# A change to a kernel

A Trainium2 kernel in raw Bass. Each change is traced through the code before it is run; then its result is given, and at the end why.

## The inputs

From the reference program:

~~~python
kernel_name = 'mk_flamingo_gated_d4_seqx_r8_579d6e'
~~~

The reference program's inputs, by name, type and shape:

~~~text
x: float32 [4, 256, 128]
ctx_1024: float32 [4, 64, 128]
mask_Bx1x1xS2_ff0: float32 [4, 1, 1, 64]
mask_SxS_bc0: bool [256, 256]
g_xattn: float32 [4]
g_ffn: float32 [4]
L0_xattn_query_kernel: float32 [16, 128, 64]
L0_xattn_key_kernel: float32 [16, 128, 64]
L0_xattn_value_kernel: float32 [16, 128, 64]
L0_xattn_projection_kernel: float32 [16, 64, 128]
L0_xattn_projection_bias: float32 [128]
L0_ffn_W1: float32 [512, 128]
L0_ffn_b1: float32 [512]
L0_ffn_W2: float32 [128, 512]
L0_ffn_b2: float32 [128]
L0_ffn_scale: float32 []
L1_xattn_WQ: float32 [128, 1024]
L1_xattn_bQ: float32 [1024]
L1_xattn_WK: float32 [128, 1024]
L1_xattn_bK: float32 [1024]
L1_xattn_WV: float32 [128, 1024]
L1_xattn_bV: float32 [1024]
L1_xattn_WO: float32 [1024, 128]
L1_xattn_bO: float32 [128]
L1_ffn_expert_tokens: float32 [8, 128]
L1_ffn_W1: float32 [8, 128, 512]
L1_ffn_b1: float32 [8, 512]
L1_ffn_W2: float32 [8, 512, 512]
L1_ffn_b2: float32 [8, 512]
L1_ffn_W3: float32 [8, 512, 128]
L1_ffn_b3: float32 [8, 128]
L2_xattn_Wq: float32 [128, 128]
L2_xattn_bq: float32 [128]
L2_xattn_Wk: float32 [128, 128]
L2_xattn_bk: float32 [128]
L2_xattn_Wv: float32 [128, 128]
L2_xattn_bv: float32 [128]
L2_ffn_gate_w: float32 [8, 128]
L2_ffn_gate_up_proj: float32 [8, 1024, 128]
L2_ffn_down_proj: float32 [8, 128, 512]
L3_xattn_Wq: float32 [128, 128]
L3_xattn_Wk: float32 [128, 128]
L3_xattn_Wv: float32 [128, 128]
L3_xattn_hist_W: float32 [128, 256]
L3_xattn_hist_b: float32 [256]
L3_xattn_hist_ln_g: float32 [256]
L3_xattn_hist_ln_b: float32 [256]
L3_xattn_ctx_W1: float32 [256, 64]
L3_xattn_ctx_b1: float32 [64]
L3_xattn_ctx_W2: float32 [64, 1]
L3_xattn_ctx_b2: float32 [1]
L3_xattn_kg_W1: float32 [256, 128]
L3_xattn_kg_b1: float32 [128]
L3_xattn_kg_ln_g: float32 [128]
L3_xattn_kg_ln_b: float32 [128]
L3_xattn_kg_W2: float32 [128, 144]
L3_xattn_kg_b2: float32 [144]
L3_xattn_proj_W: float32 [128, 128]
L3_xattn_proj_b: float32 [128]
L3_ffn_router_w: float32 [8, 128]
L3_ffn_gate_w: float32 [8, 128, 256]
L3_ffn_up_w: float32 [8, 128, 256]
L3_ffn_down_w: float32 [8, 256, 128]
~~~

## The kernel

This version passes the check below. Parts that the changes do not touch are left out, as marked.

~~~python
import numpy as np
import concourse.bass as bass
from concourse import mybir
from contextlib import ExitStack, nullcontext
F32 = mybir.dt.float32
BF16 = mybir.dt.bfloat16
I32 = mybir.dt.int32
U32 = mybir.dt.uint32
U8 = mybir.dt.uint8
ALU = mybir.AluOpType
ACT = mybir.ActivationFunctionType
AX = mybir.AxisListType.X
P = 128
B, S, D = 4, 256, 128
T = B * S
NT = T // P
C = 64
# ... lines 18 to 20 left out
        self.sem, self.n, self.top, self.mark = sem, 0, None, 0
    def add(self, instruction, by=1):
# ... lines 23 to 35 left out
    current = None
# ... lines 37 to 39 left out
        Together.current = self
        self.opened = self.block.__enter__()
    def __exit__(self, *error):
        Together.current = None
# ... lines 44 to 46 left out
class Scope:
# ... lines 48 to 66 left out
    def sb(self, name, shape, dtype=F32):
        return self.stack.enter_context(self.nc.sbuf_tensor(f"{self.name}_{name}", shape, dtype))
    def psum(self, name, shape, dtype=F32):
        return self.stack.enter_context(self.nc.psum_tensor(f"{self.name}_{name}", shape, dtype))
# ... lines 71 to 123 left out
def head_operands(nc, a, keep, name, weights, biases, scale, scores_rhs, values_rhs, score_bias, out_bias,
                  out_bias_rows, load_ahead=None):
    pairs = 8
    with Scope(nc, name) as s:
        wq, wk, wv = (s.sb(n, [P, pairs * P]) for n in ("wq", "wk", "wv"))
        wo = s.sb("wo", [P, pairs, D])
        wq_t = s.sb("wq_t", [P, 2, P])
        k_t = s.sb("k_t", [P, 2, B * C])
        v_diag = s.sb("v_diag", [P, 2, B, 2, C])
        bias_rows = s.sb("bias_rows", [3 * pairs, P])
        bias = s.sb("bias", [P, 3 * pairs])
        ps = s.psum("ps", [P, 8, 512])
        names = ["loaded", "bias_loaded", "bias_turned", "bias_kept", "wq_turned", "wq_kept", "kv_made", "k_kept",
                 "v_kept", "scores_made", "scores_kept", "bias_done", "values_made",
                 "values_kept", "diag_zeroed", "out_bias_loaded"]
        sem = {n: s.sem(n) for n in names}
        loads = 4
        with s.block() as block:
            @block.sync
            def _(sp):
                for to, w in zip((wq, wk, wv), weights[:3]):
                    if len(w.shape) == 3:
                        sp.dma_start(to[:].rearrange("i (h o) -> i h o", o=C),
# ... lines 147 to 149 left out
                wo_rows = weights[3].rearrange("h o n -> (h o) n") if len(weights[3].shape) == 3 else weights[3]
                sp.dma_start(wo[:], wo_rows.rearrange("(p r) n -> r p n", r=P)).then_inc(sem["loaded"], 16)
                if biases:
                    for n, v in enumerate(biases):
                        sp.dma_start(bias_rows[n * pairs:(n + 1) * pairs, :],
                                     v.rearrange("(p r) -> p r", r=P)).then_inc(sem["bias_loaded"], 16)
                sp.dma_start(out_bias_rows[:], row(out_bias).to_broadcast([P, D])).then_inc(sem["out_bias_loaded"], 16)
# ... lines 157 to 164 left out
            def _(pe):
                def project(p):
                    u, cols = p % 2, slice(p * P, (p + 1) * P)
                    if p >= 2:
                        pe.wait_ge(sem["wq_kept"], p - 1)
                        pe.wait_ge(sem["k_kept"], p - 1)
                        pe.wait_ge(sem["v_kept"], 2 * (p - 1))
                    pe.transpose(ps[:, 2 + u, 0:P], wq[:, cols], keep.identity[:]).then_inc(sem["wq_turned"], 1)
                    pe.matmul(ps[:, u, 0:256], wk[:, cols], keep.ctx_t[:], start=True, stop=True)
                    pe.matmul(ps[:, u, 256:512], wv[:, cols], keep.ctx_t[:], start=True, stop=True)\
                        .then_inc(sem["kv_made"], 1)
                def fold(p):
                    u = p % 2
                    pe.wait_ge(sem["wq_kept"], p + 1)
                    pe.wait_ge(sem["k_kept"], p + 1)
# ... lines 180 to 183 left out
                    for e in range(2):
                        rows = slice(e * C, (e + 1) * C)
                        mm = pe.matmul(ps[:, 4 + e, 0:256], wq_t[rows, u, :], k_t[rows, u, :], start=True, stop=True)
                        if biases:
                            mm = pe.matmul(ps[:, 4 + e, 256:512], bias[rows, p:p + 1].to_broadcast([C, P]),
                                           k_t[rows, u, :], start=True, stop=True)
                        mm.then_inc(sem["scores_made"], 1)
                    pe.wait_ge(sem["v_kept"], 2 * (p + 1))
# ... lines 192 to 199 left out
                if biases:
                    pe.wait_ge(sem["bias_loaded"], 48)
                    pe.transpose(ps[:, 7, 0:3 * pairs], bias_rows[:], keep.identity[0:3 * pairs, 0:3 * pairs])\
# ... lines 203 to 205 left out
                for p in range(pairs):
                    if p + 1 < pairs:
# ... lines 208 to 210 left out
            def _(act):
# ... lines 212 to 217 left out
                for p in range(pairs):
                    if p + 1 < pairs:
                        keep_wq(p + 1)
                    act.wait_ge(sem["scores_made"], 2 * (p + 1))
                    act.activation(scores_rhs[:, :, p * P:(p + 1) * P].rearrange("i b (e k) -> i e b k", e=2),
                                   ps[:, 4:6, 0:256].rearrange("i e (b k) -> i e b k", b=B), ACT.Copy, scale=scale)\
                        .then_inc(sem["scores_kept"], 1)
                    if biases:
                        act.activation(score_bias[:, :, p * P:(p + 1) * P].rearrange("i b (e k) -> i e b k", e=2),
# ... lines 227 to 229 left out
            def _(dve):
                if biases:
                    dve.wait_ge(sem["bias_turned"], 1)
                    dve.tensor_copy(bias[:], ps[:, 7, 0:3 * pairs]).then_inc(sem["bias_kept"], 1)
                    dve.wait_ge(sem["bias_kept"], 1)
                def keep_kv(p):
# ... lines 236 to 239 left out
                    bk = bias[:, pairs + p:pairs + p + 1] if biases else 0.0
                    dve.tensor_scalar(k_t[:, u, :], ps[:, u, 0:256], bk, None, ALU.add).then_inc(sem["k_kept"], 1)
                    if p >= 2:
                        dve.wait_ge(sem["values_made"], p - 1)
                    for e in range(2):
                        rows = slice(e * C, (e + 1) * C)
                        bv = bias[rows, 2 * pairs + p:2 * pairs + p + 1] if biases else 0.0
                        dve.tensor_scalar(v_diag[rows, u, :, e, :],
                                          ps[rows, u, 256:512].rearrange("r (b k) -> r b k", b=B), bv, None, ALU.add)\
                            .then_inc(sem["v_kept"], 1)
                dve.wait_ge(sem["diag_zeroed"], 1)
                keep_kv(0)
                for p in range(pairs):
                    if p + 1 < pairs:
                        keep_kv(p + 1)
                    dve.wait_ge(sem["values_made"], p + 1)
                    dve.tensor_copy(values_rhs[:, :, p, :], ps[:, 6 + p % 2, :].rearrange("r (b n) -> r b n", b=B))\
                        .then_inc(sem["values_kept"], 1)
def cross_attention(nc, a, keep, name, scores_rhs, values_rhs, score_bias, out_bias_rows, gate, query=None,
                    query_scale=1.0):
    heads, pairs = 16, 8
    width = values_rhs.shape[3]
    own_columns = width < D
    with Scope(nc, name) as s:
# ... lines 264 to 270 left out
        e = s.sb("e", [P, 2, heads, C])
        probs_t = s.sb("probs_t", [P, 2, pairs, P])
        top = s.sb("top", [P, 2, heads])
        total = s.sb("total", [P, 2, heads])
        inverse = s.sb("inverse", [P, 2, heads])
        change = s.sb("change", [P, 2, D])
        ps_scores = s.psum("ps_scores", [P, 2, heads, C])
        ps_turned = s.psum("ps_turned", [P, 2, 4, P])
        ps_out = s.psum("ps_out", [P, 512])
        ps_xn = s.psum("ps_xn", [P, 512])
        names = ["stats_made", "moments_made", "var_ready", "rstd_ready", "xn_ready", "xn_turned",
                 "xn_kept", "q_made", "q_kept", "scores_made", "top_found", "biased", "centred", "exp_done", "total_made",
                 "inverse_made", "probs_ready", "probs_turned", "probs_kept", "out_made", "change_made", "x_done"]
        sem = {n: s.sem(n) for n in names}
        with s.block() as block:
            @block.gpsimd
            def _(pool):
                pool.wait_ge(sem["var_ready"], 1)
                pool.tensor_tensor(rstd[:], var_eps[:], keep.neg_half[:, 0:NT], ALU.pow).then_inc(sem["rstd_ready"], 1)
                def normalise(t, u):
# ... lines 291 to 299 stand in the diff
                    pe.wait_ge(sem["xn_ready"], t + 1)
                    if not first:
                        pe.wait_ge(sem["xn_kept"], t)
                    if query and not first:
                        pe.wait_ge(sem["q_kept"], t)
                    pe.transpose(ps_xn[:, 0:P], xn[:, u, :], keep.identity[:]).then_inc(sem["xn_turned"], 1)
# ... lines 306 to 309 left out
                def scores(t, u, b, first=False):
                    pe.wait_ge(sem["q_kept" if query else "xn_kept"], t + 1)
                    if not first:
                        pe.wait_ge(sem["centred"], t - 1)
                    for half in range(2):
                        mm = pe.matmul(ps_scores[:, u, 8 * half:8 * half + 8, :].rearrange("p h k -> p (h k)"),
                                       q_t[:, u, :], scores_rhs[:, b, 512 * half:512 * half + 512],
# ... lines 317 to 323 stand in the diff
                        for p in range(4 * half, 4 * half + 4):
                            mm = pe.transpose(ps_turned[:, half, p % 4, :],
                                              e[:, u, 2 * p:2 * p + 2, :].rearrange("p h k -> p (h k)"),
                                              keep.identity[:])
                        mm.then_inc(sem["probs_turned"], 1)
                def output(t, u, b, first=False):
                    if not first:
                        pe.wait_ge(sem["change_made"], t)
                    for p in range(pairs):
                        if p % 4 == 0:
                            pe.wait_ge(sem["probs_kept"], 2 * t + 1 + p // 4)
                        to = ps_out[:, p * width:(p + 1) * width] if own_columns else ps_out[:, 0:D]
                        mm = pe.matmul(to, probs_t[:, u, p, :], values_rhs[:, b, p, :],
                                       start=own_columns or p == 0, stop=own_columns or p == pairs - 1)
# ... lines 338 to 351 left out
                with pe.Fori(1, NT // 2 - 1) as i:
# ... lines 353 to 355 left out
            def _(act):
                def keep_xn(t, u, first=False):
# ... lines 358 to 361 left out
                    if query:
# ... lines 363 to 365 left out
                        act.activation(q_t[:, u, :], ps_xn[:, P:2 * P], ACT.Identity, bias=query[1],
                                       scale=query_scale)\
                            .then_inc(sem["q_kept"], 1)
                def exp(t, u):
                    act.wait_ge(sem["centred"], t + 1)
                    act.activation(e[:, u], e[:, u], ACT.Exp).then_inc(sem["exp_done"], 1)
# ... lines 372 to 390 left out
                with act.Fori(1, NT // 2 - 1) as i:
# ... lines 392 to 394 left out
            def _(dve):
# ... lines 396 to 403 left out
                def normalise(t, u, first=False):
                    if not first:
                        dve.wait_ge(sem["xn_turned"], t - 1)
                    dve.tensor_scalar(xn[:, u, :], keep.x[:, bass.ds(t, 1), :].rearrange("p a d -> p (a d)"),
                                      moments[:, bass.ds(t, 1), 0:1].rearrange("p a d -> p (a d)"),
                                      rstd[:, bass.ds(t, 1)], ALU.subtract, ALU.mult).then_inc(sem["xn_ready"], 1)
                def centre(t, u, b, first=False):
                    dve.wait_ge(sem["scores_made"], t + 1)
                    if not first:
# ... lines 413 to 421 stand in the diff
                    dve.wait_ge(sem["top_found"], t + 1)
# ... lines 423 to 428 stand in the diff
                    if not first:
                        dve.wait_ge(sem["probs_ready"], t - 1)
# ... lines 431 to 437 stand in the diff
                    dve.scalar_tensor_tensor(out=xt, in0=change[:, u, :], scalar=gate, in1=xt, op0=ALU.mult,
                                             op1=ALU.add).then_inc(sem["x_done"], 1)
                normalise(0, 0, True)
                normalise(1, 1, True)
                for t in range(2):
                    centre(t, t, 0, t == 0)
                    normalise(t + 2, t)
                    sums(t, t, t == 0)
                def step(i, last):
                    for u in range(2):
                        t = 2 * i + u
                        centre(t, u, i)
                        if not last:
                            normalise(t + 2, u)
                        update(t - 2, u)
                        sums(t, u)
                with dve.Fori(1, NT // 2 - 1) as i:
# ... lines 455 to 462 left out
    def __init__(self, nc, s, name, before=0):
        self.before, self.gathers_before = before, [16 * before * ((TILES + 1) // 2), 16 * before * (TILES // 2)]
# ... lines 465 to 470 left out
def route(nc, keep, name, routes, router, gate, weighted):
    with Scope(nc, name) as s:
# ... lines 473 to 478 left out
        before = s.sb("before", [P, P])
# ... lines 480 to 494 left out
        base = s.sb("base", [P, EXPERTS])
        names = ["router_loaded", "router_turned", "router_kept", "logits_made", "logits_kept", "chosen_ready",
                 "counted", "steps", "gap_ready", "exp_done", "tokens_stored", "order_ready", "order_made",
                 "tables_set", "cut"]
        sem = {n: s.sem(n) for n in names}
        with s.block() as block:
# ... lines 501 to 542 left out
            def _(act):
# ... lines 544 to 546 left out
                if weighted:
                    act.wait_ge(sem["gap_ready"], 1)
                    act.activation(grown[:], gap[:], ACT.Exp).then_inc(sem["exp_done"], 1)
            @block.vector
            def _(dve):
# ... lines 552 to 572 left out
                if weighted:
                    dve.wait_ge(sem["exp_done"], 1)
                    then(dve.tensor_scalar(denominator[:], grown[:], 1.0, None, ALU.add))
                    then(dve.reciprocal(gap[:], denominator[:]))
# ... lines 577 to 630 left out
def pairs_of_tiles(engine, first, last, step):
    pairs = (last - first + 1) // 2
    with engine.Fori(0, pairs) as i:
        for u in range(2):
            step(first + 2 * i + u, (first + u) % 2)
    for j in range(first + 2 * pairs, last + 1):
# ... lines 637 to 656 left out
def gelu_experts(nc, keep, name, routes, w1, w2, w3, b1, b2, b3):
    hidden = w1.shape[2]
    chunks = hidden // P
    with Scope(nc, name) as s:
# ... lines 661 to 668 left out
        sem = {n: s.sem(n) for n in names}
        sem["stored"] = [s.sem("stored0"), s.sem("stored1")]
        with s.block() as block:
# ... lines 672 to 678 left out
            def _(pe):
# ... lines 680 to 744 left out
                with pe.Fori(1, (TILES - 3) // 2) as i:
# ... lines 746 to 757 left out
            def _(act):
                def gelu(j, u, rows_turned, read, source, to, bias, done, first):
# ... lines 760 to 763 left out
                    for c in range(chunks):
                        act.activation(to[:, u, c, :], source[:, c * P:(c + 1) * P], ACT.Gelu,
                                       bias=bias[:, bass.ds(e * chunks + c, 1)]).then_inc(done, 1)
# ... lines 767 to 778 left out
                with act.Fori(0, (TILES - 3) // 2) as i:
# ... lines 780 to 783 left out
            def _(dve):
# ... lines 785 to 821 left out
                with dve.Fori(1, (TILES - 3) // 2) as i:
# ... lines 823 to 830 left out
def gated_experts(nc, keep, name, routes, w_in, w_out):
    width = w_in.shape[2] // 2
    chunks = width // P
    banks = 2 * width // 512
    with Scope(nc, name) as s:
        slots, slots_t = s.sb("slots", [P, 2, D]), s.sb("slots_t", [P, 2, P])
        gated, gated_t = s.sb("gated", [P, 2, width]), s.sb("gated_t", [P, 2, chunks, P])
# ... lines 838 to 842 left out
        sem = {n: s.sem(n) for n in names}
        sem["stored"] = [s.sem("stored0"), s.sem("stored1")]
        flat_in = ps_in[:].rearrange("p b n -> p (b n)")
        def gate_part(u):
            return flat_in[:, 0:width] if banks == 2 else flat_in[:, 512 * u:512 * u + width]
        def up_part(u):
            return flat_in[:, width:2 * width] if banks == 2 else flat_in[:, 512 * u + width:512 * u + 2 * width]
        lag = 0 if banks == 2 else 1
        with s.block() as block:
# ... lines 852 to 858 left out
            def _(pe):
# ... lines 860 to 906 left out
                with pe.Fori(1, (TILES - 3) // 2) as i:
# ... lines 908 to 916 left out
            def _(act):
# ... lines 918 to 922 left out
                def keep_gated(j, u, first=False):
# ... lines 924 to 926 left out
                    act.activation(gated_t[:, u, :, :].rearrange("p c k -> p (c k)"), ps_t[:, 0:width], ACT.Copy)\
# ... lines 928 to 933 left out
                with act.Fori(0, (TILES - 3) // 2) as i:
# ... lines 935 to 939 left out
            def _(dve):
# ... lines 941 to 966 left out
                with dve.Fori(1, (TILES - 3) // 2) as i:
# ... lines 968 to 996 left out
def turn_gated_weights(nc, a, keep, name, gate_up, down, w_in, w_out):
    width = down.shape[2]
    jobs = []
    for e in range(EXPERTS):
        for n in range(2 * width // 512):
# ... lines 1002 to 1028 left out
def conv_kernels(nc, a, keep, name, taps):
    heads, wide, inner = 16, 2 * D, 64
    with Scope(nc, name) as s:
# ... lines 1032 to 1039 left out
        inner_act, one = s.sb("inner_act", [inner, B * C]), s.sb("one", [1, 1])
        aw, aw_top, aw_sum = s.sb("aw", [1, B, C]), s.sb("aw_top", [1, B]), s.sb("aw_sum", [1, B])
# ... lines 1042 to 1053 left out
        sem = {n: s.sem(n) for n in names}
        def rows_of(v, rows, n):
            return row(a[v]).to_broadcast([rows, n])
        with s.block() as block:
# ... lines 1058 to 1073 left out
            def _(pool):
# ... lines 1075 to 1077 left out
                pool.memset(ones[0:C, 0:1], 1.0).then_inc(sem["ones_set"], 1)
                pool.memset(ones[C:P, 1:2], 1.0).then_inc(sem["ones_set"], 1)
# ... lines 1080 to 1087 left out
            def _(pe):
# ... lines 1089 to 1101 left out
                for c in range(2):
                    mm = pe.matmul(ps[0:inner, 2, 0:B * C], ctx_w1[:, c, :], eh_t[:, c].rearrange("p u k -> p (u k)"),
# ... lines 1104 to 1106 left out
                pe.matmul(ps[0:1, 3, 0:B * C], ctx_w2[:], inner_act[:], start=True, stop=True).then_inc(sem["aw_made"], 1)
# ... lines 1108 to 1134 left out
            def _(act):
# ... lines 1136 to 1139 left out
                act.activation(inner_act[:], ps[0:inner, 2, 0:B * C], ACT.Gelu, bias=ctx_b1[:, 0:1])\
# ... lines 1141 to 1219 left out
def conv_attention_any_mask(nc, a, keep, name, taps, gate):
    heads, wide = 16, 8
    scale = float(wide) ** -0.5
    with Scope(nc, name) as s:
        ps = s.psum("ps", [P, 8, 512])
        norm = Normed(s, keep, ps[:, 0], ps[:, 1])
        wq, wk, wv, proj = (s.sb(n, [P, D]) for n in ("wq", "wk", "wv", "proj"))
# ... lines 1227 to 1230 left out
        k_spread = s.sb("k_spread", [P, heads, S])
# ... lines 1232 to 1235 left out
        top, total, inverse = s.sb("top", [P, 2]), s.sb("total", [P, 2]), s.sb("inverse", [P, 2])
        mixed, mixed_t = s.sb("mixed", [P, 2, D]), s.sb("mixed_t", [P, 2, P])
        change = s.sb("change", [P, 2, D])
        names = ["loaded", "mask_loaded", "tables", "tables_done", "mask_ready", "q_made", "q_kept", "v_kept", "k_ready",
                 "spread", "scores_made", "scored_ready", "kernel_steps", "kernel_ready", "conv_made", "biased", "topped",
                 "exp_done", "turned", "turned_kept", "mixed_made", "inverted", "band_made", "mixed_ready", "mixed_turned",
                 "mixed_kept", "out_made", "changed", "x_done", "zeroed"]
        sem = {n: s.sem(n) for n in names}
        with s.block() as block:
            @block.sync
            def _(sp):
                with sp.If(keep.mask_is_odd(sp) > 0):
                    for to, w in zip((wq, wk, wv, proj), ("Wq", "Wk", "Wv", "proj_W")):
                        sp.dma_start(to[:], a["L3_xattn_" + w]).then_inc(sem["loaded"], 16)
                    sp.dma_start(proj_rows[:], row(a["L3_xattn_proj_b"]).to_broadcast([P, D])).then_inc(sem["loaded"], 16)
                    sp.dma_start(mask_u8[:], a["mask_SxS_bc0"].rearrange("(u i) j -> i u j", i=P))\
                        .then_inc(sem["mask_loaded"], 16)
# ... lines 1253 to 1276 left out
            def _(pe):
                with pe.If(keep.mask_is_odd(pe) > 0):
# ... lines 1279 to 1283 left out
                    with pe.Fori(0, B) as b:
                        xt = norm.xt[:, bass.ds(2 * b, 2), :].rearrange("p t k -> p (t k)")
                        pe.wait_ge(sem["x_done"], b + 1)
                        pe.matmul(ps[:, 2, 0:S], wq[:], xt, start=True, stop=True)
                        pe.matmul(ps[:, 2, S:2 * S], wk[:], xt, start=True, stop=True)
                        pe.matmul(ps[:, 3, 0:S], wv[:], xt, start=True, stop=True).then_inc(sem["q_made"], 1)
# ... lines 1290 to 1293 left out
                        with pe.Fori(0, heads) as h:
                            n = b * heads + h
                            pe.wait_ge(sem["spread"], b + 1)
                            pe.wait_ge(sem["v_kept"], b + 1)
                            pe.wait_ge(sem["scored_ready"], n + 1)
                            for u in range(2):
                                mm = pe.matmul(ps[:, 5, u * S:(u + 1) * S], q_t[:, u * P:(u + 1) * P],
                                               k_spread[:, bass.ds(h, 1), :].rearrange("p a j -> p (a j)"),
# ... lines 1302 to 1313 left out
                            pe.wait_ge(sem["exp_done"], 2 * (n + 1))
# ... lines 1315 to 1334 left out
            def _(act):
                with act.If(keep.mask_is_odd(act) > 0):
                    norm.scalar(act)
                    act.wait_ge(sem["loaded"], 80)
                    with act.Fori(0, B * heads) as n:
                        act.wait_ge(sem["topped"], n + 1)
                        act.wait_ge(sem["mixed_made"], n + 1)
                        for u in range(2):
                            act.activation(e[:, u, :], e[:, u, :], ACT.Exp, bias=top[:, u:u + 1],
                                           accum_out=total[:, u:u + 1]).then_inc(sem["exp_done"], 1)
            @block.vector
            def _(dve):
                with dve.If(keep.mask_is_odd(dve) > 0):
# ... lines 1348 to 1354 left out
                    dve.wait_ge(sem["mask_loaded"], 16)
# ... lines 1356 to 1359 left out
                    with dve.Fori(0, B) as b:
# ... lines 1361 to 1365 left out
                        dve.tensor_tensor(k_spread[:], k_t[:, None, :].to_broadcast([P, heads, S]),
# ... lines 1367 to 1369 left out
                        dve.tensor_copy(v[:].rearrange("p u d -> p (u d)"), ps[:, 4, 0:2 * D]).then_inc(sem["v_kept"], 1)
                        with dve.Fori(0, heads) as h:
# ... lines 1372 to 1393 left out
                            dve.tensor_tensor(e[:], ps[:, 6, :].rearrange("p (u j) -> p u j", u=2), masked[:], ALU.add)\
                                .then_inc(sem["biased"], 1)
                            dve.wait_ge(sem["biased"], n + 1)
# ... lines 1397 to 1401 left out
                            dve.reciprocal(inverse[:], total[:]).then_inc(sem["inverted"], 1)
                            dve.wait_ge(sem["inverted"], n + 1)
                            dve.wait_ge(sem["mixed_made"], n + 2)
                            for u in range(2):
                                dve.tensor_scalar(mixed[:, u, bass.ds(h * wide, wide)], ps[:, 4, u * wide:(u + 1) * wide],
                                                  inverse[:, u:u + 1], None, ALU.mult).then_inc(sem["mixed_ready"], 1)
# ... lines 1408 to 1411 left out
                        dve.tensor_tensor(change[:], ps[:, 3, 0:2 * D].rearrange("p (u d) -> p u d", u=2),
# ... lines 1413 to 1415 left out
                        dve.scalar_tensor_tensor(out=xb, in0=change[:], scalar=gate, in1=xb, op0=ALU.mult, op1=ALU.add)\
# ... lines 1417 to 1423 left out
        sem = {n: s.sem(n) for n in names}
# ... lines 1425 to 1454 left out
def conv_attention_causal(nc, a, keep, name, taps, gate):
    heads, wide, R, G = 16, 8, 4, 4
# ... lines 1457 to 1461 left out
    with Scope(nc, name) as s:
# ... lines 1463 to 1465 left out
        wq, wk, wv, proj, bias = (s.sb(n, [P, D]) for n in ("wq", "wk", "wv", "proj", "bias"))
# ... lines 1467 to 1485 left out
        inverse = s.sb("inverse", [P, NT, heads])
        mixed, mixed_t, change = s.sb("mixed", [P, NT, D]), s.sb("mixed_t", [P, NT, P]), norm.xn
        names = ["loaded", "padded", "tables", "tables_made", "widened", "taps_steps", "taps_taken", "jobs_made", "act_read",
                 "dve_read", "key_steps_dve", "key_steps_pool", "keys_ready_dve", "keys_ready_pool", "products_made",
                 "near_kept", "misc_made",
                 "misc_read", "scores_made", "scores_read", "maxed", "centred", "near_centred", "exp_done", "near_exp",
                 "near_steps", "near_ready", "turned", "turned_kept", "pv_made", "acc_made", "gap_ready", "gap_exp",
                 "joined", "inverted", "mixed_ready", "biased_x", "x_done"]
        sem = {n: s.sem(n) for n in names}
# ... lines 1495 to 1526 left out
        with s.block() as block:
            @block.sync
            def _(sp):
                with sp.If(keep.mask_is_odd(sp) < 1):
                    for to, w in zip((wq, wk, wv, proj), ("Wq", "Wk", "Wv", "proj_W")):
                        sp.dma_start(to[:], a["L3_xattn_" + w]).then_inc(sem["loaded"], 16)
                    sp.dma_start(bias[:], row(a["L3_xattn_proj_b"]).to_broadcast([P, D])).then_inc(sem["loaded"], 16)
                    sp.wait_ge(sem["loaded"], 80)
            @block.gpsimd
            def _(pool):
                with pool.If(keep.mask_is_odd(pool) < 1):
# ... lines 1538 to 1612 left out
                    def add_change(b):
                        pool.wait_ge(sem["misc_read"], uses.index(("project", b)) + 1)
                        pool.wait_ge(sem["biased_x"], 1)
                        pool.tensor_tensor(keep.x[:, 2 * b:2 * b + 2], keep.x[:, 2 * b:2 * b + 2],
                                           change[:, 2 * b:2 * b + 2], ALU.add).then_inc(sem["x_done"], 1)
# ... lines 1618 to 1631 left out
            def _(pe):
                with pe.If(keep.mask_is_odd(pe) < 1):
# ... lines 1634 to 1638 left out
                    for n, (what, half, which, _) in enumerate(jobs):
# ... lines 1640 to 1647 left out
                        elif what in ("q_f", "k_f"):
                            mm = pe.matmul(bank(n), (wq if what == "q_f" else wk)[:], of_batches, start=True, stop=True)
                        else:
                            for t in range(4):
                                at = (t % 2) * P + 1 - which
                                mm = pe.matmul(bank(n)[:, t * D:(t + 1) * D], xt[:, 2 * half + t // 2, at:at + P], wv[:],
# ... lines 1654 to 1702 left out
                    def turn(n):
                        for g in range(G):
                            if g % 2 == 0:
                                pe.wait_ge(sem["exp_done"], 2 * n + g // 2 + 1)
# ... lines 1707 to 1736 left out
            def _(act):
                with act.If(keep.mask_is_odd(act) < 1):
# ... lines 1739 to 1758 left out
                    def misc(use):
# ... lines 1760 to 1769 left out
                        else:
                            act.activation(change[:, 2 * b:2 * b + 2].rearrange("p t k -> p (t k)"), ps[:, 6, 0:2 * D],
                                           ACT.Copy, scale=gate).then_inc(sem["misc_read"], 1)
                    def exp(n):
                        b, t, j = units[n]
                        for half in range(2):
                            act.wait_ge(sem["centred"], R * n + 2 * half + 2)
                            act.activation(e[:, n % 2, 2 * half:2 * half + 2], e[:, n % 2, 2 * half:2 * half + 2], ACT.Exp)\
                                .then_inc(sem["exp_done"], 1)
# ... lines 1779 to 1805 left out
            def _(dve):
                with dve.If(keep.mask_is_odd(dve) < 1):
                    norm.vector(dve)
                    dve.wait_ge(sem["loaded"], 80)
                    for n, w in enumerate((wq, wk)):
# ... lines 1811 to 1842 left out
                    dve.scalar_tensor_tensor(out=keep.x[:], in0=bias[:, None, :].to_broadcast([P, NT, D]), scalar=gate,
# ... lines 1844 to 1846 left out
                    def centre(n):
# ... lines 1848 to 1875 left out
                        for g in range(G):
                            done = dve.tensor_tensor(e[:, n % 2, g], scored[g],
# ... lines 1878 to 1904 left out
                    def normalise(n):
                        b, t, j = units[n]
                        m = 2 * b + t
                        if t:
                            dve.wait_ge(sem["joined"], 3 * (b + 1))
                        else:
                            dve.wait_ge(sem["acc_made"], n + 1)
                        dve.reciprocal(inverse[:, m], acc[:, n, :, wide]).then_inc(sem["inverted"], 1)
                        dve.wait_ge(sem["inverted"], m + 1)
                        dve.tensor_tensor(mixed[:, m].rearrange("p (h d) -> p h d", h=heads), acc[:, n, :, 0:wide],
                                          inverse[:, m, :, None].to_broadcast([P, heads, wide]), ALU.mult).then_inc(sem["mixed_ready"], 1)
                    centre(0)
                    for n in range(len(units)):
# ... lines 1918 to 1920 left out
                        if n % 3 == 0:
                            if n:
                                normalise(n - 1)
                            normalise(n)
                        if n % 3 == 1 and n // 3 + 2 < B:
                            products_of(n // 3 + 2)
                    normalise(len(units) - 1)
class Keep:
    def __init__(self, s):
        self.x = s.sb("x", [P, NT, D])
        self.ctx_t = s.sb("ctx_t", [P, B * C])
# ... lines 1932 to 1947 left out
            def _(sp):
                sp.dma_start(out.rearrange("b (u p) d -> p (b u) d", p=P), keep.x[:]).then_inc(stored, 16)
                sp.wait_ge(stored, 16)
def latent_operands(nc, a, keep, name, scores_rhs, values_rhs, score_bias, wq, bias_q, scale, out_bias_rows,
                    load_ahead):
# ... lines 1953 to 1964 stand in the diff
            @block.sync
            def _(sp):
# ... lines 1967 to 1974 stand in the diff
                    .then_inc(sem["out_bias_loaded"], 16)
                sp.wait_ge(sem["out_bias_loaded"], 16)
                sp.wait_ge(sem["weights_loaded"], 48)
                load_ahead(sp)
            @block.gpsimd
            def _(pool):
                pool.memset(head_mask[:], 1.0).then_inc(sem["ones_set"], 1)
                pool.memset(values_rhs[:], 0.0).then_inc(sem["rhs_zeroed"], 1)
                pool.wait_ge(sem["ones_set"], 1)
                pool.affine_select(out=head_mask[:], in_=head_mask[:], compare_op=ALU.is_ge, fill=0.0, base=0,
                                   pattern=[[-wide, heads]], channel_multiplier=1).then_inc(sem["lower_cut"], 1)
# ... lines 1986 to 1996 stand in the diff
                pe.matmul(ps[:, 0, 0:B * C], wk[:], keep.ctx_t[:], start=True, stop=True).then_inc(sem["k_made"], 1)
                pe.wait_ge(sem["ctx_doubled"], 1)
                for b in range(B):
                    mm = pe.matmul(ps[:, 1, b * D:(b + 1) * D], ctx_twice[:, b, :, :].rearrange("p e k -> p (e k)"),
                                   wv[:], start=True, stop=True)
                mm.then_inc(sem["v_made"], 1)
            @block.scalar
            def _(act):
                act.wait_ge(sem["bias_loaded"], 32)
                act.activation(bias_q[:], bias_q[:], ACT.Copy, scale=scale).then_inc(sem["q_scaled"], 1)
                act.wait_ge(sem["v_made"], 1)
                act.wait_ge(sem["rhs_zeroed"], 1)
                for e in range(2):
                    rows = slice(e * C, (e + 1) * C)
                    act.activation(values_rhs[rows, :, :, e * wide:(e + 1) * wide],
                                   ps[rows, 1, :].rearrange("r (b p e d) -> r b p e d", b=B, e=2, d=wide)[:, :, :, e, :],
                                   ACT.Copy).then_inc(sem["v_kept"], 1)
            @block.vector
            def _(dve):
                dve.tensor_copy(ctx_twice[:], keep.ctx_t[:].rearrange("p (b k) -> p b k", b=B)[:, :, None, :]
                                .to_broadcast([P, B, 2, C])).then_inc(sem["ctx_doubled"], 1)
                dve.wait_ge(sem["k_made"], 1)
                dve.wait_ge(sem["bias_loaded"], 32)
                dve.tensor_scalar(k_t[:], ps[:, 0, 0:B * C], bias_k[:, 0:1], None, ALU.add).then_inc(sem["k_kept"], 1)
                dve.wait_ge(sem["k_kept"], 1)
                dve.wait_ge(sem["mask_made"], 1)
                for b in range(B):
                    dve.tensor_tensor(scores_rhs[:, b, :].rearrange("p (h k) -> p h k", h=heads),
                                      k_t[:, None, b * C:(b + 1) * C].to_broadcast([P, heads, C]),
                                      head_mask[:, :, None].to_broadcast([P, heads, C]), ALU.mult)\
                        .then_inc(sem["k_spread"], 1)
# ... lines 2028 to 2069 left out
def lora_ffn(nc, a, keep, name, gate):
    with Scope(nc, name) as s:
# ... lines 2072 to 2078 left out
        hidden, change = s.sb("hidden", [P, 2, 4, S]), s.sb("change", [P, 2, 2, D])
        names = ["loaded", "w_turned", "w_kept", "b1_turned", "b1_kept", "odd_scaled", "even_made", "own_made",
                 "hidden_made", "gelu_done", "out_made", "change_made", "x_done"]
        sem = {n: s.sem(n) for n in names}
        with s.block() as block:
# ... lines 2084 to 2140 left out
            def _(act):
# ... lines 2142 to 2145 left out
                for b in range(B):
# ... lines 2147 to 2149 left out
                    for j in range(4):
                        act.activation(hidden[:, b % 2, j, :], ps[:, 4 + j // 2, (j % 2) * S:(j % 2 + 1) * S],
                                       ACT.Gelu, bias=b1[:, j:j + 1]).then_inc(sem["gelu_done"], 1)
            @block.vector
            def _(dve):
# ... lines 2155 to 2179 left out
                def update(b):
                    dve.wait_ge(sem["out_made"], b + 1)
                    dve.tensor_tensor(change[:, b % 2], ps[:, 6 + b % 2, 0:2 * D].rearrange("p (u d) -> p u d", u=2),
                                      b2[:, None, :].to_broadcast([P, 2, D]), ALU.add).then_inc(sem["change_made"], 1)
                    dve.wait_ge(sem["change_made"], b + 1)
                    dve.scalar_tensor_tensor(out=keep.x[:, 2 * b:2 * b + 2, :], in0=change[:, b % 2], scalar=gate,
# ... lines 2186 to 2219 left out
def program(nc, a, out):
    with Scope(nc, "keep") as s:
# ... lines 2222 to 2225 left out
        with Scope(nc, "experts1") as own:
            w = GeluWeights(own)
            with Scope(nc, "attention01") as q:
                scores_rhs, values_rhs = q.sb("scores_rhs", [P, B, 16 * C]), q.sb("values_rhs", [P, B, 8, D])
                out_bias = q.sb("out_bias", [P, D])
                head_operands(nc, a, keep, "operands0",
                              [a[f"L0_xattn_{n}_kernel"] for n in ("query", "key", "value", "projection")], None,
                              0.125, scores_rhs, values_rhs, None, a["L0_xattn_projection_bias"], out_bias,
                              lambda sp: load_gelu_weights(a, w, sp))
                cross_attention(nc, a, keep, "attention0", scores_rhs, values_rhs, None, out_bias, gate(0, 0))
            lora_ffn(nc, a, keep, "ffn0", gate(1, 0))
            with Scope(nc, "attention1") as q:
                scores_rhs, values_rhs = q.sb("scores_rhs", [P, B, 16 * C]), q.sb("values_rhs", [P, B, 8, D])
                out_bias = q.sb("out_bias", [P, D])
                score_bias = q.sb("score_bias", [P, B, 16 * C])
                head_operands(nc, a, keep, "operands1", [a[f"L1_xattn_{n}"] for n in ("WQ", "WK", "WV", "WO")],
                              [a[f"L1_xattn_{n}"] for n in ("bQ", "bK", "bV")], 0.125, scores_rhs, values_rhs,
                              score_bias, a["L1_xattn_bO"], out_bias)
                cross_attention(nc, a, keep, "attention1", scores_rhs, values_rhs, score_bias, out_bias, gate(0, 1))
# ... lines 2245 to 2248 left out
            with Together(nc):
                combine(nc, keep, "combine1", routes)
                check_mask(nc, a, keep, "mask")
        with Scope(nc, "experts23") as own:
# ... lines 2253 to 2257 left out
            with Scope(nc, "raw2") as raw:
                gate_up, down = raw.sb("gate_up", [P, EXPERTS, 8, D]), raw.sb("down", [P, EXPERTS, 512])
                keep.raw_loaded = [raw.sem("gate_up_loaded"), raw.sem("down_loaded")]
                def load_gated_weights(sp):
                    sp.dma_start(gate_up[:], a["L2_ffn_gate_up_proj"].rearrange("e (c i) h -> i e c h", i=P))\
                        .then_inc(keep.raw_loaded[0], 16)
                    sp.dma_start(down[:], a["L2_ffn_down_proj"].rearrange("e h i -> h e i"))\
                        .then_inc(keep.raw_loaded[1], 16)
                    sp.dma_start(w_in3[:, :, 0:256], a["L3_ffn_gate_w"].rearrange("e d i -> d e i")).then_inc(loaded3, 16)
                    sp.dma_start(w_in3[:, :, 256:512], a["L3_ffn_up_w"].rearrange("e d i -> d e i"))\
                        .then_inc(loaded3, 16)
# ... lines 2269 to 2277 stand in the diff
                                    gate(0, 2), (wq[:], bias_q[:]), 8 ** -0.5)
                turn_gated_weights(nc, a, keep, "weights2", gate_up, down, w_in2, w_out2)
            routes = Routes(nc, experts2, "ffn2", 1)
            route(nc, keep, "route2", routes, a["L2_ffn_gate_w"], gate(1, 2), True)
            gated_experts(nc, keep, "gated2", routes, w_in2, w_out2)
# ... lines 2283 to 2298 left out
def kernel(**inputs):
# ... lines 2300 to 2303 left out
    for name, value in inputs.items():
        value = np.ascontiguousarray(value)
        if not value.shape:
            value = value.reshape(1)
        arrays["in_" + name] = value
        a[name] = nc.dram_tensor("in_" + name, value.shape, mybir.dt.from_np(value.dtype), kind="ExternalInput").ap()
# ... lines 2310 to 2312 left out
~~~

## The check

Each version is built for the chip and then run in the instruction-level simulator with its race detector on. The run must end, and the outputs must be finite and agree with the reference within bounds. A version can fail by a data race, a semaphore race, a deadlock, NaN or inf, wrong values, a read of memory that it has not written, or a refusal by the build. The simulator fills memory that was never written with NaN and refuses most reads of bytes that still belong to an earlier tile. The race detector takes semaphore waits and drains, with what follows from them, as order. Queue order serves between TensorE's matmuls and transposes, except in the row-tile case below; on another engine it does not order a compute instruction's write after an earlier compute instruction's read, whatever the distance. It also counts as data races, when nothing orders them, two engines on one PSUM bank and 32-partition quadrant, reads included; two matmuls from different row tiles of one tiling mode into one bank and quadrant; and two Pool instructions in which different Q7 cores both read or both write the same 16 partitions, the cores being counted from each operand's start partition. A wait on an engine's compute instruction covers its earlier compute instructions. Most reads of SBUF or PSUM bytes last written under another tensor's name are refused, padding included.

## Change 1, to the kernel above

~~~diff
--- before.py
+++ after.py
@@ -291,9 +291,10 @@
                     pool.wait_ge(sem["inverse_made"], t + 1)
                     pool.tensor_tensor(e[:, u], e[:, u], inverse[:, u, :, None].to_broadcast([P, heads, C]), ALU.mult)\
                         .then_inc(sem["probs_ready"], 1)
-                with pool.Fori(0, NT // 2) as i:
-                    for u in range(2):
-                        normalise(2 * i + u, u)
+                if not own_columns:
+                    with pool.Fori(0, NT // 2) as i:
+                        for u in range(2):
+                            normalise(2 * i + u, u)
             @block.tensor
             def _(pe):
                 def turn_xn(t, u, first=False):
@@ -317,7 +318,7 @@
                                        start=True, stop=True)
                     mm.then_inc(sem["scores_made"], 1)
                 def turn_probs(t, u, first=False):
-                    pe.wait_ge(sem["probs_ready"], t + 1)
+                    pe.wait_ge(sem["exp_done" if own_columns else "probs_ready"], t + 1)
                     for half in range(2):
                         if not first:
                             pe.wait_ge(sem["probs_kept"], 2 * t - 1 + half)
@@ -413,9 +414,10 @@
                         dve.wait_ge(sem["probs_turned"], 2 * (t - 1))
                     scored = ps_scores[:, u]
                     if score_bias is not None:
-                        dve.tensor_tensor(e[:, u].rearrange("p h k -> p (h k)"),
-                                          ps_scores[:, u].rearrange("p h k -> p (h k)"), score_bias[:, b, :],
-                                          ALU.add).then_inc(sem["biased"], 1)
+                        bias = score_bias[:, b, :]
+                        bias = (bias.rearrange("p (h k) -> p h k", h=heads) if score_bias.shape[2] > C else
+                                bias.rearrange("p (x k) -> p x k", x=1).to_broadcast([P, heads, C]))
+                        dve.tensor_tensor(e[:, u], ps_scores[:, u], bias, ALU.add).then_inc(sem["biased"], 1)
                         dve.wait_ge(sem["biased"], t + 1)
                         scored = e[:, u]
                     dve.tensor_reduce(top[:, u, :], scored, AX, ALU.max).then_inc(sem["top_found"], 1)
@@ -423,6 +425,8 @@
                     dve.tensor_tensor(e[:, u], scored, top[:, u, :, None].to_broadcast([P, heads, C]), ALU.subtract)\
                         .then_inc(sem["centred"], 1)
                 def sums(t, u, first=False):
+                    if own_columns:
+                        return
                     dve.wait_ge(sem["exp_done"], t + 1)
                     dve.tensor_reduce(total[:, u, :], e[:, u], AX, ALU.add).then_inc(sem["total_made"], 1)
                     dve.wait_ge(sem["total_made"], t + 1)
@@ -431,7 +435,20 @@
                     dve.reciprocal(inverse[:, u, :], total[:, u, :]).then_inc(sem["inverse_made"], 1)
                 def update(t, u):
                     dve.wait_ge(sem["out_made"], t + 1)
-                    dve.tensor_tensor(change[:, u, :], ps_out[:, 0:D], out_bias_rows[:], ALU.add)\
+                    made = ps_out[:, 0:D]
+                    if own_columns:
+                        parts = ps_out[:, 0:pairs * width].rearrange("p (x w) -> p x w", w=width)
+                        split = change[:, u, :].rearrange("p (h d) -> p h d", h=heads)
+                        dve.reciprocal(inverse[:, u, :].rearrange("p (x e) -> p x e", e=2), parts[:, :, width - 2:width])\
+                            .then_inc(sem["inverse_made"], 1)
+                        dve.wait_ge(sem["inverse_made"], t + 1)
+                        dve.tensor_tensor(split.rearrange("p (x e) d -> p x e d", e=2),
+                                          parts[:, :, 0:width - 2].rearrange("p x (e d) -> p x e d", e=2),
+                                          inverse[:, u, :].rearrange("p (x e y) -> p x e y", e=2, y=1).to_broadcast(
+                                              [P, pairs, 2, (width - 2) // 2]), ALU.mult).then_inc(sem["total_made"], 1)
+                        dve.wait_ge(sem["total_made"], t + 1)
+                        made = change[:, u, :]
+                    dve.tensor_tensor(change[:, u, :], made, out_bias_rows[:], ALU.add)\
                         .then_inc(sem["change_made"], 1)
                     dve.wait_ge(sem["change_made"], t + 1)
                     xt = keep.x[:, bass.ds(t, 1), :].rearrange("p a d -> p (a d)")
@@ -1953,12 +1970,12 @@
     heads = 16
     wide = D // heads
     with Scope(nc, name) as s:
-        wk, wv, mask = s.sb("wk", [P, D]), s.sb("wv", [P, D]), s.sb("mask", [P, B * C])
+        wk, wv = s.sb("wk", [P, D]), s.sb("wv", [P, D])
         ctx_twice = s.sb("ctx_twice", [P, B, 2, C])
         bias_k, head_mask, k_t = s.sb("bias_k", [P, 1]), s.sb("head_mask", [P, heads]), s.sb("k_t", [P, B * C])
         ps = s.psum("ps", [P, 2, 512])
         names = ["weights_loaded", "bias_loaded", "mask_loaded", "ones_set", "lower_cut", "mask_made", "k_made",
-                 "k_kept", "v_made", "rhs_zeroed", "v_kept", "k_spread", "bias_spread", "q_scaled", "ctx_doubled",
+                 "k_kept", "v_made", "rhs_zeroed", "v_kept", "k_spread", "ones_placed", "q_scaled", "ctx_doubled",
                  "out_bias_loaded"]
         sem = {n: s.sem(n) for n in names}
         with s.block() as block:
@@ -1967,8 +1984,10 @@
                 sp.dma_start(wk[:], a["L2_xattn_Wk"]).then_inc(sem["weights_loaded"], 16)
                 sp.dma_start(wv[:], a["L2_xattn_Wv"]).then_inc(sem["weights_loaded"], 16)
                 sp.dma_start(wq[:], a["L2_xattn_Wq"]).then_inc(sem["weights_loaded"], 16)
-                sp.dma_start(mask[:], a["mask_Bx1x1xS2_ff0"].rearrange("b x y k -> (x y) (b k)").to_broadcast([P, B * C]))\
+                sp.dma_start(score_bias[:].rearrange("p b k -> p (b k)"),
+                             a["mask_Bx1x1xS2_ff0"].rearrange("b x y k -> (x y) (b k)").to_broadcast([P, B * C]))\
                     .then_inc(sem["mask_loaded"], 16)
+                sp.wait_ge(sem["mask_loaded"], 16)
                 for to, v in ((bias_k, "L2_xattn_bk"), (bias_q, "L2_xattn_bq")):
                     sp.dma_start(to[:], a[v].rearrange("(p c) -> p c", c=1)).then_inc(sem["bias_loaded"], 16)
                 sp.dma_start(out_bias_rows[:], row(a["L2_xattn_bv"]).to_broadcast([P, D]))\
@@ -1986,11 +2005,13 @@
                 pool.wait_ge(sem["lower_cut"], 1)
                 pool.affine_select(out=head_mask[:], in_=head_mask[:], compare_op=ALU.is_ge, fill=0.0, base=wide - 1,
                                    pattern=[[wide, heads]], channel_multiplier=-1).then_inc(sem["mask_made"], 1)
-                pool.wait_ge(sem["mask_loaded"], 16)
-                for b in range(B):
-                    pool.tensor_copy(score_bias[:, b, :].rearrange("p (h k) -> p h k", h=heads),
-                                     mask[:, None, b * C:(b + 1) * C].to_broadcast([P, heads, C]))\
-                        .then_inc(sem["bias_spread"], 1)
+                pool.wait_ge(sem["rhs_zeroed"], 1)
+                pool.wait_ge(sem["mask_made"], 1)
+                for e in range(2):
+                    if e:
+                        pool.wait_ge(sem["ones_placed"], e)
+                    pool.memset(values_rhs[e * C:(e + 1) * C, :, :, 2 * wide + e:2 * wide + e + 1], 1.0)\
+                        .then_inc(sem["ones_placed"], 1)
             @block.tensor
             def _(pe):
                 pe.wait_ge(sem["weights_loaded"], 48)
@@ -2269,9 +2290,9 @@
                     sp.dma_start(w_out3[:], a["L3_ffn_down_w"].rearrange("e (c i) d -> i e c d", i=P))\
                         .then_inc(loaded3, 16)
                 with Scope(nc, "attention2") as q:
-                    scores_rhs, values_rhs = q.sb("scores_rhs", [P, B, 16 * C]), q.sb("values_rhs", [P, B, 8, 16])
+                    scores_rhs, values_rhs = q.sb("scores_rhs", [P, B, 16 * C]), q.sb("values_rhs", [P, B, 8, 18])
                     out_bias = q.sb("out_bias", [P, D])
-                    score_bias, wq, bias_q = q.sb("score_bias", [P, B, 16 * C]), q.sb("wq", [P, D]), q.sb("bias_q", [P, 1])
+                    score_bias, wq, bias_q = q.sb("score_bias", [P, B, C]), q.sb("wq", [P, D]), q.sb("bias_q", [P, 1])
                     latent_operands(nc, a, keep, "operands2", scores_rhs, values_rhs, score_bias, wq, bias_q, 8 ** -0.5,
                                     out_bias, load_gated_weights)
                     cross_attention(nc, a, keep, "attention2", scores_rhs, values_rhs, score_bias, out_bias,
~~~

### Trace

1. Hunks in order.
 - Pool's `normalise` loop in `cross_attention` runs only when `own_columns` is false (touches `e`, `inverse`, `probs_ready`).
 - PE's `turn_probs` waits on `exp_done` instead of `probs_ready` for `own_columns`.
 - DVE's `centre` adds the bias through a 3-D view, spread over heads when `score_bias.shape[2]` equals C.
 - `sums` returns at once for `own_columns`.
 - `update` takes reciprocals of two PSUM columns per pair and multiplies into `change`, then adds the bias (`inverse_made`, `total_made` reused).
 - `latent_operands` loses `mask` and `bias_spread`, gains `ones_placed`; the mask goes by DMA straight into `score_bias`; SP waits for it.
 - Pool sets ones in columns 16 and 17 of `values_rhs`.
 - `values_rhs` becomes [P,4,8,18], `score_bias` [P,4,64].

2. Who takes which path? `width = values_rhs.shape[3]`: 128 for attention0 and attention1, so `own_columns` is false there. Attention2 has 18, so true. Only the bias view changes for attention1: `score_bias.shape[2]` is 1024 > 64, giving `p h k` with h=16, k=64, the same elements as the flat form. Attention0 passes None.

3. Removed `probs_ready` increments: which printed waits go with them? `turn_probs` now asks for `exp_done` in this path, and the wait in `sums` with `probs_ready, t - 1` lies after the new `return`. Pool's `inverse_made, t + 1` wait sits inside `normalise`, which is not called. Some ACT and PE lines are left out, so no claim is made for them; no printed wait is stranded.

4. Does PE read finished exponentials? ACT's `exp(t)` writes `e[:, u]` and increments `exp_done` by 1. For t=0 PE waits for 1, for t=5 for 6, for t=7 for 8. No other printed line increments `exp_done` here, so the value t+1 names exp(t).

5. Is `e[:, u]` reused too soon? `centre(2)` waits `probs_turned` for 2*(2-1)=2, both halves of tile 0; `centre(7)` waits for 12, tiles 0 to 5. PE's transposes of tile t-2 are then complete, and through `exp_done` so is ACT's write. `dve.wait_ge(sem["probs_turned"], 2 * (t - 1))` stands before the bias add, so the first DVE write of `e` is behind it. Pool no longer touches `e` on this path.

6. Did the waits in `sums` protect something else on DVE? `top[:, u, :]` is rewritten at t after the subtract of t-2 read it. `centre(t-1)` waits `top_found` for t, on a reduce issued after that subtract, and a wait covers earlier instructions of the engine. `ps_scores` reuse hangs on `centred, t - 1`: for t=2 that is 1, tile 0's subtract, whose in0 is `e` after `biased`; the PSUM-reading add is earlier still. Both hold without `sums`.

7. Values. Pair p's matmul writes `ps_out[:, p*18:(p+1)*18]`; the last ends at 144 of 512, one bank. Each has start=True: per the Trainium skill's PSUM page that clears bits over the bank and leaves other columns' data, and no column accumulates a second time. Row e*64+k of `probs_t` is head 2p+e. Ones in column 16 are on rows 0..63 and in column 17 on rows 64..127, the rest zero, so columns 16 and 17 are the two heads' sums. `inverse[:, u]` as `(x e)` puts them at 2p+e. Columns 0..15 as `(e d)` with d=8 go to `change` at 16p+8e+d, head h=2p+e. The multiply gives the same quotient as normalising beforehand, in fp32. The maximum was subtracted, so each sum is at least about 1 and the reciprocal is finite.

8. DVE order in `update`. Reciprocal increments `inverse_made`, then a wait for t+1: one increment per tile since the one in `sums` is skipped. The multiply increments `total_made`, waited for at t+1, likewise single. The add reads and writes `change[:, u, :]` after that wait. Could the multiply at t overwrite `change[:, u]` while the fused add of t-2 still reads it? `update(t-1)` waited `change_made` for t, on an instruction issued after that reader. `inverse[:, u]` at t follows the wait on `total_made` of t-2, its last reader. Both closed.

9. Is `ps_out` refilled early? PE's `output(t)` waits `change_made` for t. That add no longer reads PSUM, but the reciprocal and multiply before it on DVE were waited for. So bank and quadrant accesses of DVE and PE stay apart, for t=1 (value 1) as for t=7 (value 7).

10. Operands. Multiply: in0 PSUM [128,8,2,8], steps 18, 8, 1; in1 SBUF broadcast; output SBUF, all three free dims. One PSUM input only, as the PSUM page requires, and the scalar-operand page names `s3s3d3_tt` as three 3-D patterns. The reciprocal has two free dims. Bias add: in0 PSUM [128,16,64], in1 [128,1,64] broadcast to 16, output `e[:, u]`. With the loop register as b, only the offset is dynamic, as it was.

11. `score_bias` load: destination [128, 256] contiguous, source broadcast [128, 256], b*64+k on both sides, so `score_bias[:, b, :]` is batch b's mask. SP itself waits `mask_loaded` for 16 before the block ends, taking the place of Pool's removed wait.

12. Pool's ones. The zero fill runs cores 0-7 over 128 partitions; the ones on rows 64..127 count cores from the start partition, so cores differ. Is there order? `pool.wait_ge(sem["rhs_zeroed"], 1)` stands before them. The second memset waits `ones_placed` for 1. ACT writes columns 0..15 after its own `rhs_zeroed` wait, so no byte is shared with columns 16 and 17. PE reads `values_rhs` only in the next block; the block's closing code is left out, as it is for ACT's `v_kept` writes. All 18 columns are written by the fill, hence nothing unwritten is read.

13. Deadlock? The printed dependencies of `turn_probs` shrink from sums, reciprocal and Pool to `exp_done` alone. `update(t)` still needs only `out_made` t+1. No new edge points backward. Space: `values_rhs` grows 256 B per partition while `score_bias` shrinks by 15360 B.

14. Weighing: no fault found. The riskiest new access is DVE's multiply from `ps_out` against PE's next `output`, closed by PE's wait on `change_made`, which the add issued after the multiply increments. Small residue: the three-free-dim `tensor_tensor` and the left-out lines. The forecast is a pass.

Verdict before the run: it passes the check (chance of passing: 85 in 100).

### Result

The version passed the check.

## Why change 1 passed

A near version failed with a data race:

~~~text
RaceCondition: Serialization hazard (Pool instruction with Q7 core 4 writing SBUF partitions 64-79 then Pool instruction with Q7 core 0 writing SBUF partitions 64-79): the earlier instruction is Pool instruction #85 and engine Pool is only synchronized with Pool instructions through #84 when the current instruction issues; two Q7 cores both reading, or both writing, the same 16 SBUF partitions at the same time can corrupt data and hang the Pool engine (seen on trn2 hardware). Make the Pool engine wait for the earlier instruction's completion before it issues the current one.
Earlier instruction:
[cut]
~~~

From that version to this one:

~~~diff
--- before.py
+++ after.py
@@ -2007,5 +2007,8 @@
                                    pattern=[[wide, heads]], channel_multiplier=-1).then_inc(sem["mask_made"], 1)
                 pool.wait_ge(sem["rhs_zeroed"], 1)
+                pool.wait_ge(sem["mask_made"], 1)
                 for e in range(2):
+                    if e:
+                        pool.wait_ge(sem["ones_placed"], e)
                     pool.memset(values_rhs[e * C:(e + 1) * C, :, :, 2 * wide + e:2 * wide + e + 1], 1.0)\
                         .then_inc(sem["ones_placed"], 1)
~~~

The change places Pool's first compute instruction in that block that starts at partition 64: `pool.memset(values_rhs[e * C:(e + 1) * C, ...], 1.0)` with e=1. Cores are counted from the operand's start, so there core 0 writes partitions 64-79, while core 4 writes them in any instruction over 128 partitions from 0. The message states the rule: two Q7 cores writing the same 16 partitions need a wait for the earlier instruction's completion. It names partitions, not a tensor, so different bytes do not help.

Between the second `affine_select` and the ones, the near version waits only on `rhs_zeroed`. That covers the `values_rhs` fill, but not the second `affine_select`, which increments `mask_made` and is issued later. The message as printed does not name the tensors. By the printed order of Pool's instructions and waits, #85 is that `affine_select`, and #84, through which Pool is synchronized, the first, covered by the `lower_cut` wait. The memset with e=0 writes only partitions 0-63 with cores 0-3, so it cannot be the instruction with core 4.

`pool.wait_ge(sem["mask_made"], 1)` covers the pair. The two memsets do not overlap each other: they write 0-63 and 64-127. But the `ones_placed` wait before the second memset is on the first memset, which is issued after the `affine_select`, and a wait covers an engine's earlier instructions. So it covers the pair as well. A version with only one of the two waits is not run.

On a chip. No chip run of this version is shown, and a pass in the simulator leaves that open.

The trace in hindsight. The forecast was right, but step 12 missed the deciding pair. It saw that "cores differ" only for the zero fill, and named the `rhs_zeroed` and `ones_placed` waits without saying that the second also covers an instruction issued after the fill. The second `affine_select`, issued after that fill and also over 128 partitions, goes unmentioned, as does the `mask_made` wait that covers it. The near version had the `rhs_zeroed` wait and still raced. Step 14 ranked the PSUM multiply as riskiest, not this place.

Step 13 is false in "to `exp_done` alone": `turn_probs` also keeps its wait on `probs_kept`, `2 * t - 1 + half`. Its conclusion stands.

Steps 3 and 12 name left-out lines, the ACT and PE remainder and the block's end. The pass settles for the checker step 14's doubt about three free dimensions.

To carry over. When a Pool instruction is added that starts at a partition other than 0, check every earlier Pool instruction not yet waited for or drained, on any tensor, for a different core that likewise reads, or likewise writes, the same 16 partitions; a wait on one of them does not cover those issued after it.
